# Gathered embeddings, causal attention and a routed expert MLP over eight batches

A Trainium2 kernel in raw Bass, and a series of changes to it. Each change is traced through the code, then its result is given.

Each of the eight batches passes through four overlapping stages: rows of the table are gathered and normalised, queries and keys are prepared, attention runs in 20 chunks (`NS`), and the MLP follows. All five engines walk the same schedule of iterations `b` from -2 to 8 with 20 steps each; `on(b)` selects which stages are live, and `T_EVENTS`, `F_EVENTS` and `MAX_AT` fix the work on `T`, `F` and `M` in each step. Score banks `S`, `prob` and most per-batch tensors alternate between two buffers, `prob_h` and `prob_l` rotate over three, and the banks `Y`, `M`, `T` and `F` are single and handed on by full and free counts. Most float32r operands are carried as a high part and a low part, the low part being computed by a subtraction, as in `low_part` and `prob_l`. All ordering between engines comes from semaphores whose targets, the set-up counts aside, are computed from `b`, the step and the position of an event in its list.

## The inputs

The reference program's inputs, by name, type and shape:

~~~text
x: int32 [8, 2048]
L0_tok_ple_table: float32 [32000, 512]
L0_attn_Wq_comp: float32 [64, 64]
L0_attn_Wkv_comp: float32 [64, 64]
L0_attn_Wqc: float32 [64, 48]
L0_attn_Wqr: float32 [64, 16]
L0_attn_Wkc: float32 [64, 48]
L0_attn_Wkr: float32 [64, 16]
L0_attn_Wv: float32 [64, 64]
L0_ffn_route_id: int32 [64]
L0_ffn_Wi: float32 [128, 64]
L0_ffn_bi: float32 [128]
L0_ffn_Wr: float32 [2, 16, 128, 128]
L0_ffn_br: float32 [2, 16, 128]
L0_ffn_Ws: float32 [2, 1, 128, 128]
L0_ffn_bs: float32 [2, 1, 128]
L0_ffn_Wo: float32 [64, 128]
L0_ffn_bo: float32 [64]
~~~

## The kernel

This version passes the check below.

~~~python
from contextlib import ExitStack
import concourse.bass as bass
import numpy as np
from concourse import mybir
from concourse.alu_op_type import AluOpType as ALU
ACT = mybir.ActivationFunctionType
AX = mybir.AxisListType
F32 = mybir.dt.float32
F32R = mybir.dt.float32r
BF16 = mybir.dt.bfloat16
I32 = mybir.dt.int32
P = 128
D = 64
BATCH, SEQ = 8, 2048
VOCAB, HIDDEN = 32000, 512
SLICE = 3
ROPE = 16
HID, N_LAYERS, N_EXPERTS = 128, 2, 16
ROUTED = BATCH * SEQ // 64
EPS = 1e-5
TILES = SEQ // P
QB = 512
BLOCKS = SEQ // QB
TPB = QB // P
EW = N_LAYERS * HID + N_LAYERS
WOW = 96
NEG = -1e30
def attention_chunks():
    chunks = []
    for i in range(BLOCKS):
        for kt in range(0, TPB * i, 2):
            chunks.append((i, [(kt, 0, QB, 0, ""), (kt + 1, 0, QB, QB, "")]))
        k = TPB * i
        chunks.append((i, [(k, 0, 512, 0, "edge"), (k + 1, 128, 384, 512, "edge")]))
        chunks.append((i, [(k + 2, 256, 256, 0, "edge"), (k + 3, 256, 256, 256, "full+edge")]))
    return chunks
CHUNKS = attention_chunks()
NS = len(CHUNKS)
LAST = [max(n for n, ch in enumerate(CHUNKS) if ch[0] == i) for i in range(BLOCKS)]
PBUF = 3
LAG = 2
def max_pieces():
    return [(t, g) for t in range(TILES) for g in range(t // TPB + 1)]
PIECES = max_pieces()
NM = len(PIECES)
T_EVENTS = sorted(
    [(3 * c + 4, 0, "xT", c) for c in range(BLOCKS)]
    + [(3 * c + 5, 0, "proj", c) for c in range(BLOCKS)]
    + [(3 * c + 7, 1, "kT", c) for c in range(BLOCKS)]
    + [(3 * c + 8, 1, "qT", c) for c in range(BLOCKS)]
    + [(s, 1, "mT", c) for c, s in enumerate((12, 16, NS + 2, NS + 10))]
)
NT = len(T_EVENTS)
T_ORDER = [(k, c) for _, _, _, k, c in sorted((s % NS, pt, s >= NS, k, c) for s, pt, k, c in T_EVENTS)]
T_TAIL = [(k, c) for s, _, k, c in T_EVENTS if s >= NS]
MAX_AT = {10: 2, 11: 2, 13: 2, 14: 3, 15: 3}
MAX_AT.update({s: 2 for s in range(16, NS + 10)})
F_EVENTS = sorted(
    [(h // 2, h % 2, "attn", i) for i, h in enumerate((8, 16, 38, 4))]
    + [((h + 2 * j) // 2, h % 2, k, c) for c, h in enumerate((18, 21, 28, 31))
       for j, k in enumerate(("x2T", "in", "mlp0", "mlp1", "out"))])
NF = len(F_EVENTS)
NF0 = 3
F_ORD = {(k, c): n for n, (_, _, k, c) in enumerate(F_EVENTS)}
F_ORD0 = {("attn", i): i for i in range(3)}
def tower_kernel(nc, ids, table, consts, rope, small, wi, wo, wr, ws, brt, bst, bi, bo, route, out):
    table_rows = table.rearrange("v (s d) -> (v s) d", d=D)
    out_v = out.rearrange("b (t p) d -> b p t d", p=P)
    with ExitStack() as ctx:
        def sb(name, shape, dt=F32):
            return ctx.enter_context(nc.sbuf_tensor(name, shape, dt))
        def bank(name, n=1):
            return ctx.enter_context(nc.psum_tensor(name, [P, 512 * n], F32))
        def sem(name):
            return ctx.enter_context(nc.semaphore(name))
        ident = sb("ident", [P, P])[:, :]
        conb = sb("conb", [P, 4 * P], BF16)
        identb, full_edge, edge, edge_q = conb[:, 0:P], conb[:, P:3 * P], conb[:, 2 * P:3 * P], conb[:, 3 * P:4 * P]
        rope_sb = sb("rope_sb", [P, 2, TILES, 2, ROPE])
        wqk = sb("wqk", [P, P])
        wv = sb("wv", [P, P])
        wi_sb = sb("wi_sb", [P, HID])
        wi_h = sb("wi_h", [P, HID], F32R)
        wi_l = sb("wi_l", [P, HID], F32R)
        wo_sb = sb("wo_sb", [P, WOW])
        experts = sb("experts", [P, N_EXPERTS + 1, EW])
        bi_sb = sb("bi_sb", [P, 1])
        bo_sb = sb("bo_sb", [P, D])
        route_i = sb("route_i", [1, 64], I32)
        route_f = sb("route_f", [1, 3, 64])
        route_e = sb("route_e", [1, 64], I32)
        rows_all = sb("rows_all", [P, P + TILES], I32)
        rows_now = sb("rows_now", [P, TILES], I32)
        gate = sb("gate", [P, 1])
        lnc = sb("lnc", [P, 3])
        G = [sb(f"G{n}", [P, TILES, D]) for n in range(2)]
        xn = [sb(f"xn{n}", [P, TILES, D]) for n in range(2)]
        stat = [sb(f"stat{n}", [P, 6, TILES]) for n in range(2)]
        Xs = [sb(f"Xs{n}", [P, TILES, P], F32R) for n in range(2)]
        XT = sb("XT", [P, QB])
        QK = sb("QK", [P, TPB, P])
        rt = sb("rt", [P, 2, TPB, 2, ROPE])
        QKs = sb("QKs", [P, TPB, 4 * D], F32R)
        QT = sb("QT", [P, QB], F32R)
        K1 = [sb(f"K1{n}", [P, SEQ], F32R) for n in range(2)]
        K2 = [sb(f"K2{n}", [P, SEQ], F32R) for n in range(2)]
        Q1 = [sb(f"Q1{n}", [P, SEQ], F32R) for n in range(2)]
        Q2 = [sb(f"Q2{n}", [P, SEQ], F32R) for n in range(2)]
        pm = [sb(f"pm{n}", [P, TPB, BLOCKS]) for n in range(2)]
        nm = [sb(f"nm{n}", [P, TPB]) for n in range(2)]
        mrow = sb("mrow", [TPB, P], F32R)
        prob_h = [sb(f"prob_h{n}", [P, 1024], F32R) for n in range(PBUF)]
        prob_l = [sb(f"prob_l{n}", [P, 1024], F32R) for n in range(PBUF)]
        prob = [sb(f"prob{n}", [P, 1024]) for n in range(2)]
        con = prob[0][:, 0:3 * P]
        sm = prob[1][0:D, 0:448]
        smc = prob[1][0:D, QB:QB + P]
        ids_i = prob[0][:, 3 * P:4 * P].bitcast(I32)
        ids_f = prob[0][:, 4 * P:6 * P].rearrange("p (n t) -> p n t", n=2)
        YS = sb("YS", [P, QB])
        rec = sb("rec", [P, TPB])
        att = sb("att", [P, TPB, D])
        H1 = [sb(f"H1{n}", [P, TILES, D]) for n in range(2)]
        H1b = sb("H1b", [P, TILES, D])
        X2s = sb("X2s", [P, TILES, P], F32R)
        X2T = sb("X2T", [P, QB], F32R)
        hid = [sb(f"hid{n}", [P, QB]) for n in range(3)]
        wexp = [sb(f"wexp{n}", [P, 2, EW]) for n in range(2)]
        O = [sb(f"O{n}", [P, TPB, D]) for n in range(2)]
        S = [bank(f"S{n}", 2) for n in range(2)]
        Y = bank("Y")
        M = bank("M")
        T = bank("T")
        F = bank("F")
        ids_in = sem("ids_in")
        load = sem("load")
        load2 = sem("load2")
        ready = sem("ready")
        folded = sem("folded")
        rows_ready = sem("rows_ready")
        gathered = sem("gathered")
        hres_in = sem("hres_in")
        ln_sum = [sem(f"ln_sum{n}") for n in range(2)]
        ln_xc = [sem(f"ln_xc{n}") for n in range(2)]
        ln_var = [sem(f"ln_var{n}") for n in range(2)]
        ln_sq = [sem(f"ln_sq{n}") for n in range(2)]
        ln_x = [sem(f"ln_x{n}") for n in range(2)]
        ln_h = [sem(f"ln_h{n}") for n in range(2)]
        ln_l = [sem(f"ln_l{n}") for n in range(2)]
        ones_in = sem("ones_in")
        turned = sem("turned")
        roped = sem("roped")
        split = sem("split")
        dup = [sem(f"dup{n}") for n in range(2)]
        mrow_in = sem("mrow_in")
        nm_ready = sem("nm_ready")
        s_full = sem("s_full")
        ph_ready, p_ready = sem("ph_ready"), sem("p_ready")
        pl_dve, pl_pool = sem("pl_dve"), sem("pl_pool")
        p_used = sem("p_used")
        y_free = sem("y_free")
        m_full, m_free = sem("m_full"), sem("m_free")
        t_full, t_free = sem("t_full"), sem("t_free")
        f_full, f_free = sem("f_full"), sem("f_free")
        h1_done = sem("h1_done")
        h1b_ready = sem("h1b_ready")
        w_in = [sem(f"w_in{n}") for n in range(2)]
        out_dma = [sem(f"out_dma{n}") for n in range(2)]
        def due(n):
            return not isinstance(n, int) or n > 0
        def t_at(k, c, b):
            tail = (k, c) in T_TAIL
            if isinstance(b, int) and b == 0 and not tail:
                return [o for o in T_ORDER if o not in T_TAIL].index((k, c))
            n = T_ORDER.index((k, c))
            if isinstance(b, int) and b == BATCH - 1 and tail:
                n = T_TAIL.index((k, c))
            return NT * (b + tail) - len(T_TAIL) + n
        def f_at(k, c, it):
            if isinstance(it, int) and it == 0:
                return F_ORD0[k, c]
            n = F_ORD[k, c]
            if isinstance(it, int) and it == BATCH and k != "attn":
                n -= sum(1 for i in range(3) if F_ORD["attn", i] < n)
            return NF * it + (NF0 - NF) + n
        def piece_at(step, tail):
            s = step + NS * tail
            if s not in MAX_AT:
                return []
            first = sum(n for x, n in MAX_AT.items() if x < s)
            return list(range(first, first + MAX_AT[s]))
        def lagging(b, par, s, lag):
            return (b, par, s - lag) if s >= lag else (b - 1, 1 - par, s - lag + NS)
        def exists(b):
            return not isinstance(b, int) or 0 <= b < BATCH
        def cut(s):
            _, parts = CHUNKS[s]
            width = parts[-1][3] + parts[-1][2]
            return width, width * 5 // 8
        def iteration(step_of, b, par):
            for s in range(NS):
                step_of(b, par, s)
        def run(eng, prologue, step_of):
            prologue()
            for b in (-2, -1, 0):
                iteration(step_of, b, b % 2)
            with eng.Fori(0, 3) as j:
                iteration(step_of, j * 2 + 1, 1)
                iteration(step_of, j * 2 + 2, 0)
            for b in (7, 8):
                iteration(step_of, b, b % 2)
        def on(b):
            if not isinstance(b, int):
                return True, True, True, True
            return 0 <= b < BATCH, 0 < b <= BATCH, -1 <= b < BATCH - 1, b < BATCH - 2
        block = ctx.enter_context(nc.Block())
        @block.sync
        def _(sp):
            def prologue():
                sp.dma_start(ids_i, ids).then_inc(ids_in, 16)
                sp.dma_start(ident, consts[:, 0:P]).then_inc(load, 16)
                sp.dma_start(con, consts[:, P:4 * P]).then_inc(load, 16)
                sp.dma_start(sm, small).then_inc(load, 16)
                sp.dma_start(rope_sb[:, :, :, :, :], rope).then_inc(load, 16)
                sp.dma_start(wi_sb[:, :], wi).then_inc(load, 16)
                sp.dma_start(route_i[:, :], route).then_inc(load2, 16)
                sp.dma_start(bi_sb[:, :], bi).then_inc(load2, 16)
                sp.dma_start(bo_sb[:, :], bo).then_inc(load2, 16)
                sp.dma_start(experts[:, N_EXPERTS, 0:2 * HID], ws).then_inc(load2, 16)
                sp.dma_start(experts[:, N_EXPERTS, 2 * HID:EW], bst).then_inc(load2, 16)
                sp.dma_start(experts[:, 0:N_EXPERTS, 0:2 * HID], wr).then_inc(load2, 16)
                sp.dma_start(experts[:, 0:N_EXPERTS, 2 * HID:EW], brt).then_inc(load2, 16)
                sp.wait_ge(ready, 1)
                sp.dma_start(wo_sb[:, 0:D], wo).then_inc(load2, 16)
            def step(b, par, s):
                attends, before, prepares, _ = on(b)
                if s == 0 and isinstance(b, int) and b == 0:
                    sp.wait_ge(ready, 4)
                if s == 13 and prepares:
                    if isinstance(b, int):
                        sp.wait_ge(gathered, 256 * (b + 2))
                    if due(b):
                        sp.wait_ge(h1b_ready, b)
                    sp.dma_start(H1[1 - par][:, :, :], G[1 - par][:, :, :]).then_inc(hres_in, 16)
                for (ev, _, k, c) in T_EVENTS:
                    if ev == s and prepares:
                        nb = b + 1
                        cols = slice(QB * c, QB * c + QB)
                        if k == "kT":
                            sp.wait_ge(t_free, t_at("kT", c, nb) + 1)
                            sp.dma_start(K2[1 - par][0:D, cols].bitcast(F32),
                                         K1[1 - par][0:D, cols].bitcast(F32)).then_inc(dup[c % 2], 16)
                        if k == "qT":
                            sp.wait_ge(t_free, t_at("qT", c, nb) + 1)
                            for dst, src in ((Q1[1 - par][0:D, cols], QT[D:P, :]), (Q1[1 - par][D:P, cols], QT[D:P, :]),
                                             (Q2[1 - par][0:D, cols], QT[0:D, :])):
                                sp.dma_start(dst.bitcast(F32), src.bitcast(F32)).then_inc(dup[c % 2], 16)
                    tail = ev - NS == s and attends
                    if (ev == s and prepares or tail) and k == "mT":
                        nb, q = (b, par) if tail else (b + 1, 1 - par)
                        sp.wait_ge(t_free, t_at("mT", c, nb) + 1)
                        sp.dma_start(Q2[q][D:D + 1, QB * c:QB * c + QB].bitcast(F32),
                                     mrow[:, :].bitcast(F32)).then_inc(mrow_in, 16)
                for (ev, _, k, c) in F_EVENTS:
                    if k == "x2T" and s == ev - 2 and before:
                        if c >= 2:
                            sp.wait_ge(f_free, f_at("mlp1", c - 2, b) + 1)
                        for r in range(2):
                            e = sp.value_load(route_e[0:1, bass.ds(8 * (b - 1) + 2 * c + r, 1)],
                                              min_val=0, max_val=N_EXPERTS)
                            sp.dma_start(wexp[c % 2][:, r, :], experts[:, bass.ds(e, 1), :].rearrange(
                                "p a n -> p (a n)")).then_inc(w_in[c % 2], 16)
                    if k == "out" and s == ev and before:
                        sp.wait_ge(f_free, f_at("out", c, b) + 1)
                        sp.dma_start(out_v[bass.ds(b - 1, 1), :, TPB * c:TPB * c + TPB, :].rearrange(
                            "a p t d -> (a p) t d"), O[c % 2][:, :, :]).then_inc(out_dma[c % 2], 16)
            run(sp, prologue, step)
            for n in range(2):
                sp.wait_ge(out_dma[n], 16 * (2 * BATCH + 1))
        @block.gpsimd
        def _(pool):
            def prologue():
                nc.gpsimd.memset(gate[:, :], 0.0)
                for n, x in enumerate((1.0 / D, EPS, -0.5)):
                    nc.gpsimd.memset(lnc[:, n:n + 1], x)
                nc.gpsimd.drain()
            def centre(n, src):
                p, st = nc.gpsimd, stat[n]
                p.tensor_tensor(st[:, 1, :], st[:, 0, :], lnc[:, 0:1].broadcast_to([P, TILES]), ALU.mult)
                p.drain()
                p.tensor_tensor(xn[n][:, :, :], src, st[:, 1, :].unsqueeze(2).broadcast_to([P, TILES, D]),
                                ALU.subtract).then_inc(ln_xc[n], 1)
            def normalise(n):
                p, st = nc.gpsimd, stat[n]
                for row, op in ((2, ALU.mult), (3, ALU.add), (4, ALU.pow)):
                    p.tensor_tensor(st[:, row + 1, :], st[:, row, :],
                                    lnc[:, row - 2:row - 1].broadcast_to([P, TILES]), op)
                    p.drain()
                p.tensor_tensor(xn[n][:, :, :], xn[n][:, :, :],
                                st[:, 5, :].unsqueeze(2).broadcast_to([P, TILES, D]), ALU.mult).then_inc(ln_x[n], 1)
            def step(b, par, s):
                attends, before, prepares, looks = on(b)
                lb, _, ls = lagging(b, par, s, 1)
                if exists(lb):
                    width, w = cut(ls)
                    pool.wait_ge(p_ready, NS * lb + ls + 1)
                    nc.gpsimd.tensor_tensor(prob_l[ls % PBUF][:, w:width], prob[ls % 2][:, w:width],
                                            prob_h[ls % PBUF][:, w:width].bitcast(F32),
                                            ALU.subtract).then_inc(pl_pool, 1)
                if s == 17 and looks:
                    pool.wait_ge(ln_sum[0], b + 3)
                    centre(0, G[par][:, :, :])
                if s == 19 and looks:
                    pool.wait_ge(ln_var[0], b + 3)
                    normalise(0)
                for (ev, _, k, c) in T_EVENTS:
                    if k == "proj" and ev == s and prepares:
                        nb = b + 1
                        pool.wait_ge(t_free, t_at("proj", c, nb) + 1)
                        r = QK[:, :, :].rearrange("p t (a d) -> p t a d", a=2)[:, :, :, D - ROPE:D]
                        cos, sin = (rope_sb[:, n, TPB * c:TPB * c + TPB] for n in range(2))
                        for half in range(2):
                            nc.gpsimd.tensor_tensor(rt[:, 1, :, :, half::2], r[:, :, :, 1 - half::2],
                                                    sin[:, :, :, half::2], ALU.mult)
                        nc.gpsimd.tensor_tensor(rt[:, 0], r, cos, ALU.mult).then_inc(turned, 1)
                        pool.wait_ge(turned, 4 * nb + c + 1)
                        nc.gpsimd.tensor_tensor(r, rt[:, 0], rt[:, 1], ALU.add).then_inc(roped, 1)
                if s == 2 and before:
                    pool.wait_ge(ln_sum[1], b)
                    centre(1, H1[1 - par][:, :, :])
                if s == 5 and before:
                    pool.wait_ge(ln_var[1], b)
                    normalise(1)
                if s == 1 and looks:
                    pool.wait_ge(rows_ready, b + 3)
                    if due(16 * (b + 1)):
                        pool.wait_ge(hres_in, 16 * (b + 1))
                    nc.gpsimd.tensor_tensor(gate[:, :], gate[:, :], gate[:, :], ALU.mult)
                if 1 <= s <= TILES and looks:
                    nc.gpsimd.indirect_dma_start(
                        out=G[par][:, s - 1, :], out_offset=None, in_=table_rows,
                        in_offset=bass.IndirectOffsetOnAxis(ap=rows_now[:, s - 1:s], axis=0),
                    ).then_inc(gathered, 16)
                if s == 12 and before:
                    pool.wait_ge(h1_done, 4 * b)
                    if not isinstance(b, int) or b > 1:
                        pool.wait_ge(f_free, f_at("out", 3, b - 1) + 1)
                    nc.gpsimd.tensor_tensor(H1b[:, :, :], H1[1 - par][:, :, :],
                                            bo_sb[:, :].unsqueeze(1).broadcast_to([P, TILES, D]),
                                            ALU.add).then_inc(h1b_ready, 1)
            run(pool, prologue, step)
        @block.scalar
        def _(act):
            def prologue():
                pass
            def relu(dst, src, bias):
                return nc.scalar.activation(dst, src, ACT.Relu, bias=bias)
            def step(b, par, s):
                attends, before, prepares, looks = on(b)
                if attends:
                    n = NS * b + s
                    i, parts = CHUNKS[s]
                    width = parts[-1][3] + parts[-1][2]
                    act.wait_ge(s_full, n + 1)
                    same = [m for m in range(NS) if m % PBUF == s % PBUF]
                    used = NS * b + s - PBUF + 1 if s >= PBUF else NS * (b - 1) + same[-1] + 1
                    if due(used):
                        act.wait_ge(p_used, used)
                    nc.scalar.activation(prob_h[s % PBUF][:, 0:width], S[s % 2][:, 0:width],
                                         ACT.Exp).then_inc(ph_ready, 1)
                for point in range(2):
                    if point == 1 and attends:
                        if due(n - 1):
                            act.wait_ge(pl_dve, n - 1)
                            act.wait_ge(pl_pool, n - 1)
                        nc.scalar.activation(prob[s % 2][:, 0:width], S[s % 2][:, 0:width],
                                             ACT.Exp).then_inc(p_ready, 1)
                    lb, _, ls = lagging(b, par, s, LAG)
                    if point == 1 and exists(lb) and ls in LAST:
                        act.wait_ge(p_used, NS * lb + ls + 1)
                        nc.scalar.activation(YS[:, :], Y[:, :], ACT.Copy).then_inc(y_free, 1)
                    for (ev, pt, k, c) in T_EVENTS:
                        tail = ev - NS == s and attends
                        if pt != point or not (ev == s and prepares or tail):
                            continue
                        nb, q = (b, par) if tail else (b + 1, 1 - par)
                        act.wait_ge(t_full, t_at(k, c, nb) + 1)
                        cols = slice(QB * c, QB * c + QB)
                        if k == "xT":
                            ins = nc.scalar.activation(XT[:, :], T[:, :], ACT.Copy)
                        if k == "proj":
                            ins = nc.scalar.activation(QK[:, :, :].rearrange("p t n -> p (t n)"), T[:, :], ACT.Copy)
                        if k == "kT":
                            ins = nc.scalar.activation(K1[q][:, cols], T[:, :], ACT.Copy)
                        if k == "qT":
                            if due(64 * (2 * nb + (c + 1) // 2)):
                                act.wait_ge(dup[(c + 1) % 2], 64 * (2 * nb + (c + 1) // 2))
                            ins = nc.scalar.activation(QT[:, :], T[:, :], ACT.Copy)
                        if k == "mT":
                            if due(16 * (4 * nb + c)):
                                act.wait_ge(mrow_in, 16 * (4 * nb + c))
                            ins = nc.scalar.activation(mrow[:, :], T[0:TPB, 0:P], ACT.Copy, scale=-1.0)
                        ins.then_inc(t_free, 1)
                    for (ev, pt, k, c) in F_EVENTS:
                        if pt != point or ev != s or not before or k in ("attn", "out"):
                            continue
                        act.wait_ge(f_full, f_at(k, c, b) + 1)
                        if k == "x2T":
                            ins = nc.scalar.activation(X2T[:, :], F[:, :], ACT.Copy)
                        if k == "in":
                            ins = relu(hid[0][:, :], F[:, :], bi_sb[:, 0:1])
                        if k in ("mlp0", "mlp1"):
                            layer = int(k[3])
                            for r in range(2):
                                ins = relu(hid[layer + 1][:, ROUTED * r:ROUTED * r + ROUTED],
                                           F[:, ROUTED * r:ROUTED * r + ROUTED],
                                           wexp[c % 2][:, r, 2 * HID + layer:2 * HID + layer + 1])
                        ins.then_inc(f_free, 1)
                if s == 2 and prepares:
                    act.wait_ge(ln_x[0], b + 2)
                    if due(NS * b):
                        act.wait_ge(p_used, NS * b)
                    nc.scalar.activation(Xs[1 - par][:, :, 0:D], xn[0][:, :, :], ACT.Copy).then_inc(ln_h[0], 1)
                if s == 3 and before:
                    act.wait_ge(ln_xc[1], b)
                    act.wait_ge(ln_l[0], b + 2 if prepares else BATCH)
                    nc.scalar.activation(xn[0][:, :, :], xn[1][:, :, :], ACT.Square).then_inc(ln_sq[1], 1)
                if s == 7 and before:
                    act.wait_ge(ln_x[1], b)
                    nc.scalar.activation(X2s[:, :, 0:D], xn[1][:, :, :], ACT.Copy).then_inc(ln_h[1], 1)
                if s == 18 and looks:
                    act.wait_ge(ln_xc[0], b + 3)
                    if due(b):
                        act.wait_ge(ln_l[1], b)
                    nc.scalar.activation(xn[1][:, :, :], xn[0][:, :, :], ACT.Square).then_inc(ln_sq[0], 1)
            run(act, prologue, step)
        @block.tensor
        def _(pe):
            def prologue():
                pe.wait_ge(load, 16 * 5)
                pe.wait_ge(ready, 2)
                nc.tensor.matmul(T[:, P:P + D], sm[:, 0:P], sm[:, 256:320], start=True, stop=True)
                nc.tensor.matmul(T[:, P + D:2 * P], sm[:, P:2 * P], sm[:, 320:384], start=True, stop=True)
                nc.tensor.matmul(T[:, 2 * P:2 * P + D], smc[:, :], sm[:, 384:448], start=True,
                                 stop=True).then_inc(folded, 1)
                pe.wait_ge(ready, 3)
            def scores(b, par, s):
                n = NS * b + s
                i, parts = CHUNKS[s]
                if due(n - 1):
                    pe.wait_ge(p_ready, n - 1)
                if s == 0:
                    for d in dup:
                        pe.wait_ge(d, 128 * (b + 1))
                    pe.wait_ge(mrow_in, 16 * (4 * b + 2))
                if s == LAST[1] + 1:
                    pe.wait_ge(mrow_in, 16 * (4 * b + 3))
                if s == LAST[2] + 1:
                    pe.wait_ge(mrow_in, 16 * (4 * b + 4))
                for kt, q0, w, col, mask in parts:
                    dst = S[s % 2][:, col:col + w]
                    qs = slice(QB * i + q0, QB * i + q0 + w)
                    ks = slice(P * kt, P * kt + P)
                    nc.tensor.matmul(dst, K1[par][:, ks], Q1[par][:, qs], start=True, stop=False)
                    ins = nc.tensor.matmul(dst, K2[par][:, ks], Q2[par][:, qs], start=False, stop=not mask)
                    if mask == "edge":
                        ins = nc.tensor.matmul(dst[:, 0:P], identb, edge, start=False, stop=True)
                    if mask == "full+edge":
                        ins = nc.tensor.matmul(dst, identb, full_edge, start=False, stop=True)
                ins.then_inc(s_full, 1)
            def values(b, par, s):
                i, parts = CHUNKS[s]
                first = s == 0 or CHUNKS[s - 1][0] != i
                pe.wait_ge(ph_ready, NS * b + s + 1)
                if s == 0:
                    pe.wait_ge(ones_in, b + 1)
                if first:
                    if due(4 * b + i):
                        pe.wait_ge(y_free, 4 * b + i)
                for low in range(2):
                    if low:
                        pe.wait_ge(pl_dve, NS * b + s + 1)
                        pe.wait_ge(pl_pool, NS * b + s + 1)
                    for n, (kt, q0, w, col, _) in enumerate(parts):
                        last = s in LAST and n == len(parts) - 1 and low == 1
                        ins = nc.tensor.matmul(Y[:, q0:q0 + w], Xs[par][:, kt, :],
                                               (prob_l if low else prob_h)[s % PBUF][:, col:col + w],
                                               start=first and n == 0 and low == 0, stop=last)
                ins.then_inc(p_used, 1)
            def turn(k, c, nb, q):
                at = t_at(k, c, nb)
                if due(at):
                    pe.wait_ge(t_free, at)
                for j in range(TPB):
                    t = TPB * c + j
                    dst = T[:, P * j:P * j + P]
                    if k == "xT":
                        if j == 0 and c == 0:
                            pe.wait_ge(ln_l[0], nb + 1)
                        ins = nc.tensor.transpose(dst, Xs[q][:, t, :].bitcast(F32), ident)
                    if k == "proj":
                        if j == 0:
                            pe.wait_ge(t_free, t_at("xT", c, nb) + 1)
                        ins = nc.tensor.matmul(dst, XT[:, P * j:P * j + P], wqk[:, :], start=True, stop=True)
                    if k == "kT":
                        if j == 0:
                            pe.wait_ge(split, 4 * nb + c + 1)
                        ins = nc.tensor.transpose(dst, QKs[:, j, 2 * D:4 * D].bitcast(F32), ident)
                    if k == "qT":
                        ins = nc.tensor.transpose(dst, QKs[:, j, 0:2 * D].bitcast(F32), ident)
                if k == "mT":
                    pe.wait_ge(nm_ready, 4 * nb + c + 1)
                    ins = nc.tensor.transpose(T[0:TPB, 0:P], nm[c % 2][:, :], ident)
                ins.then_inc(t_full, 1)
            def piece(n, nb, q):
                t, g = PIECES[n]
                c = t // TPB
                if t % TPB == 0 and g == 0:
                    pe.wait_ge(dup[c % 2], 64 * (2 * nb + c // 2 + 1))
                if due(NM * nb + n):
                    pe.wait_ge(m_free, NM * nb + n)
                w = min(QB, P * (t + 1) - QB * g)
                last = g == c
                nc_w = max(w, 2 * P)
                ins = nc.tensor.matmul(M[:, 0:nc_w], Q1[q][:, P * t:P * t + P],
                                       K1[q][:, QB * g:QB * g + nc_w], start=True, stop=not last)
                if last:
                    ins = nc.tensor.matmul(M[:, w - P:w], identb, edge_q, start=False, stop=True)
                ins.then_inc(m_full, 1)
            def mlp(k, c, b):
                if due(f_at(k, c, b)):
                    pe.wait_ge(f_free, f_at(k, c, b))
                if k == "attn":
                    pe.wait_ge(y_free, 4 * b + c + 1 if c < 3 else 4 * b)
                    for j in range(TPB):
                        ins = nc.tensor.matmul(F[:, P * j:P * j + P], YS[:, P * j:P * j + P], wv[:, :],
                                               start=True, stop=True)
                if k == "x2T":
                    if c == 0:
                        pe.wait_ge(ln_l[1], b)
                    for j in range(TPB):
                        ins = nc.tensor.transpose(F[:, P * j:P * j + P], X2s[:, TPB * c + j, :].bitcast(F32), ident)
                if k == "in":
                    pe.wait_ge(f_free, f_at("x2T", c, b) + 1)
                    nc.tensor.matmul(F[:, :], wi_h[:, :], X2T[:, :], start=True, stop=False)
                    ins = nc.tensor.matmul(F[:, :], wi_l[:, :], X2T[:, :], start=False, stop=True)
                if k in ("mlp0", "mlp1"):
                    layer = int(k[3])
                    pe.wait_ge(f_free, f_at("in" if layer == 0 else "mlp0", c, b) + 1)
                    if layer == 0:
                        pe.wait_ge(w_in[c % 2], 32 * (2 * (b - 1) + c // 2 + 1))
                    for r in range(2):
                        cols = slice(ROUTED * r, ROUTED * r + ROUTED)
                        ins = nc.tensor.matmul(F[:, cols], wexp[c % 2][:, r, HID * layer:HID * layer + HID],
                                               hid[layer][:, cols], start=True, stop=True)
                if k == "out":
                    pe.wait_ge(f_free, f_at("mlp1", c, b) + 1)
                    for j in range(TPB):
                        ins = nc.tensor.matmul(F[:, P * j:P * j + WOW], hid[2][:, P * j:P * j + P],
                                               wo_sb[:, :], start=True, stop=True)
                ins.then_inc(f_full, 1)
            def step(b, par, s):
                attends, before, prepares, _ = on(b)
                if s == 0 and isinstance(b, int) and b == 0:
                    pe.wait_ge(ready, 4)
                if attends:
                    scores(b, par, s)
                todo = [(n, b + 1, 1 - par) for n in piece_at(s, 0)] if prepares else []
                todo += [(n, b, par) for n in piece_at(s, 1)] if attends else []
                half = (len(todo) + 1) // 2
                for point in range(2):
                    if point == 1:
                        lb, lpar, ls = lagging(b, par, s, LAG)
                        if exists(lb):
                            values(lb, lpar, ls)
                    now = todo[half:] if point else todo[:half]
                    if now:
                        piece(*now.pop(0))
                    for (ev, pt, k, c) in T_EVENTS:
                        if pt == point and ev == s and prepares:
                            turn(k, c, b + 1, 1 - par)
                        if pt == point and ev - NS == s and attends:
                            turn(k, c, b, par)
                    if now:
                        piece(*now.pop(0))
                    for (ev, pt, k, c) in F_EVENTS:
                        if pt == point and ev == s and (attends if k == "attn" and c < 3 else before):
                            mlp(k, c, b)
            run(pe, prologue, step)
        @block.vector
        def _(dve):
            def prologue():
                v = nc.vector
                dve.wait_ge(ids_in, 16)
                v.tensor_copy(ids_f[:, 0, :], ids_i[:, :])
                v.memset(rows_all[:, P:P + TILES].bitcast(F32), 0.0)
                v.drain()
                v.tensor_scalar(ids_f[:, 1, :], ids_f[:, 0, :], 0.0, float(VOCAB), ALU.is_lt, ALU.mult)
                v.drain()
                v.tensor_tensor(ids_f[:, 0, :], ids_f[:, 0, :], ids_f[:, 1, :], ALU.add)
                v.drain()
                v.tensor_scalar(ids_f[:, 0, :], ids_f[:, 0, :], 0.0, float(VOCAB - 1), ALU.max, ALU.min)
                v.drain()
                v.tensor_scalar(rows_all[:, 0:P], ids_f[:, 0, :], float(HIDDEN // D), float(SLICE), ALU.mult, ALU.add)
                v.drain()
                v.tensor_copy(rows_now[:, :], rows_all[:, 0:TILES]).then_inc(rows_ready, 1)
                v.memset(wo_sb[:, :], 0.0).then_inc(ready, 1)
                v.memset(wv[:, :], 0.0)
                dve.wait_ge(load, 16 * 5)
                v.tensor_scalar(smc[:, 0:D], sm[:, P:P + D], sm[:, P + D - 1:P + D], None, ALU.subtract)
                v.drain()
                v.tensor_copy(smc[:, D:P], smc[:, 0:D]).then_inc(ready, 1)
                v.tensor_copy(conb[:, 0:P], ident)
                v.tensor_copy(conb[:, P:4 * P], con)
                v.tensor_copy(wi_h[:, :], wi_sb[:, :])
                v.drain()
                v.tensor_tensor(wi_l[:, :], wi_sb[:, :], wi_h[:, :].bitcast(F32), ALU.subtract)
                dve.wait_ge(folded, 1)
                v.tensor_scalar(wqk[:, 0:D], T[:, P:P + D], D ** -0.5, None, ALU.mult)
                v.tensor_copy(wqk[:, D:P], T[:, P + D:2 * P])
                v.tensor_copy(wv[:, 0:D], T[:, 2 * P:2 * P + D])
                v.tensor_copy(wv[:, D:D + 1], ident[:, D - 1:D]).then_inc(ready, 1)
                for n in range(2):
                    v.memset(O[n][:, :, :], 0.0).then_inc(out_dma[n], 16)
                for q in (K2[0], Q2[0], K2[1], Q2[1]):
                    v.memset(q[D:P, :].bitcast(F32), 0.0)
                v.drain()
                for n in range(2):
                    v.memset(K2[n][D:D + 1, :].bitcast(F32), 1.0)
            def mlp_weights():
                v = nc.vector
                dve.wait_ge(load2, 16 * 8)
                for layer in range(N_LAYERS):
                    w = experts[:, N_EXPERTS, HID * layer:HID * layer + HID]
                    v.tensor_tensor(w, w, ident, ALU.add)
                v.drain()
                v.tensor_tensor(experts[:, 0:N_EXPERTS, :], experts[:, 0:N_EXPERTS, :],
                                experts[:, N_EXPERTS:N_EXPERTS + 1, :].broadcast_to([P, N_EXPERTS, EW]), ALU.add)
                v.tensor_copy(route_f[:, 0], route_i[:, :])
                v.drain()
                v.tensor_scalar(route_f[:, 1], route_f[:, 0], 0.0, None, ALU.is_ge)
                v.tensor_scalar(route_f[:, 2], route_f[:, 0], float(N_EXPERTS - 1), None, ALU.is_le)
                v.drain()
                v.tensor_tensor(route_f[:, 1], route_f[:, 1], route_f[:, 2], ALU.mult)
                v.tensor_scalar(route_f[:, 0], route_f[:, 0], -1.0, float(N_EXPERTS), ALU.max, ALU.min)
                v.drain()
                v.tensor_scalar(route_f[:, 0], route_f[:, 0], float(-N_EXPERTS), None, ALU.add)
                v.drain()
                v.tensor_tensor(route_f[:, 0], route_f[:, 0], route_f[:, 1], ALU.mult)
                v.drain()
                v.tensor_scalar(route_e[:, :], route_f[:, 0], float(N_EXPERTS), None, ALU.add).then_inc(ready, 1)
            def sums(n, which, src):
                nc.vector.tensor_reduce(stat[n][:, 2 * which, :], src, AX.X, ALU.add).then_inc(
                    (ln_sum if which == 0 else ln_var)[n], 1)
            def low_part(n, xs):
                nc.vector.tensor_tensor(xs[:, :, D:P], xn[n][:, :, :], xs[:, :, 0:D].bitcast(F32),
                                        ALU.subtract).then_inc(ln_l[n], 1)
            def reduce_piece(n, nb):
                t, g = PIECES[n]
                c = t // TPB
                w = min(QB, P * (t + 1) - QB * g)
                dve.wait_ge(m_full, NM * nb + n + 1)
                nc.vector.tensor_reduce(pm[c % 2][:, t % TPB, g:g + 1], M[:, 0:w], AX.X, ALU.max).then_inc(m_free, 1)
                if t % TPB == TPB - 1 and g == c:
                    nc.vector.drain()
                    nc.vector.tensor_reduce(nm[c % 2][:, :], pm[c % 2][:, :, 0:c + 1], AX.X, ALU.max).then_inc(nm_ready, 1)
                    nc.vector.drain()
            def step(b, par, s):
                v = nc.vector
                attends, before, prepares, looks = on(b)
                if s == 1 and isinstance(b, int) and b == -1:
                    mlp_weights()
                if s == 0 and looks and not (isinstance(b, int) and b == -2):
                    if due(256 * (b + 2)):
                        dve.wait_ge(gathered, 256 * (b + 2))
                    v.tensor_copy(rows_now[:, :], rows_all[:, bass.ds(TILES * (b + 2), TILES)]).then_inc(rows_ready, 1)
                if s == 3 and prepares:
                    dve.wait_ge(ln_h[0], b + 2)
                    low_part(0, Xs[1 - par])
                if s == 8 and before:
                    dve.wait_ge(ln_h[1], b)
                    low_part(1, X2s)
                if s == 17 and looks:
                    dve.wait_ge(gathered, 256 * (b + 3))
                    sums(0, 0, G[par][:, :, :])
                if s == 19 and looks:
                    dve.wait_ge(ln_sq[0], b + 3)
                    sums(0, 1, xn[1][:, :, :])
                todo = [(n, b + 1) for n in piece_at(s, 0)] if prepares else []
                todo += [(n, b) for n in piece_at(s, 1)] if attends else []
                half = (len(todo) + 1) // 2
                for point in range(2):
                    for one in (todo[half:] if point else todo[:half]):
                        reduce_piece(*one)
                    lb, _, ls = lagging(b, par, s, 1)
                    if point == 0 and exists(lb):
                        _, w = cut(ls)
                        dve.wait_ge(p_ready, NS * lb + ls + 1)
                        v.tensor_tensor(prob_l[ls % PBUF][:, 0:w], prob[ls % 2][:, 0:w],
                                        prob_h[ls % PBUF][:, 0:w].bitcast(F32),
                                        ALU.subtract).then_inc(pl_dve, 1)
                    for (ev, pt, k, c) in T_EVENTS:
                        if point == 0 or not prepares:
                            continue
                        if k == "proj" and ev + 1 == s:
                            dve.wait_ge(roped, 4 * (b + 1) + c + 1)
                            if c > 0:
                                dve.wait_ge(t_full, t_at("qT", c - 1, b + 1) + 1)
                            v.tensor_copy(QKs[:, :, D:3 * D], QK[:, :, :])
                            v.drain()
                            low = QKs[:, :, :].rearrange("p t (f d) -> p t f d", f=4)[:, :, 0:4:3, :]
                            high = QKs[:, :, D:3 * D].rearrange("p t (a d) -> p t a d", a=2)
                            v.tensor_tensor(low, QK[:, :, :].rearrange("p t (a d) -> p t a d", a=2),
                                            high.bitcast(F32), ALU.subtract).then_inc(split, 1)
                        if k == "qT" and c == 3 and ev == s:
                            dve.wait_ge(t_full, t_at("xT", 3, b + 1) + 1)
                            v.memset(Xs[1 - par][:, :, D - 1:D].bitcast(F32), 1.0)
                            v.memset(Xs[1 - par][:, :, P - 1:P].bitcast(F32), 0.0).then_inc(ones_in, 1)
                    for (ev, pt, k, c) in F_EVENTS:
                        if pt != point or ev != s:
                            continue
                        if k == "attn" and (attends if c < 3 else before):
                            hb, q = (b, par) if c < 3 else (b - 1, 1 - par)
                            tiles = slice(TPB * c, TPB * c + TPB)
                            dve.wait_ge(f_full, f_at(k, c, b) + 1)
                            dve.wait_ge(hres_in, 16 * (hb + 1))
                            f = F[:, :].rearrange("p (t n) -> p t n", n=P)
                            v.reciprocal(rec[:, :].unsqueeze(2), f[:, :, D:D + 1])
                            v.drain()
                            v.tensor_tensor(att[:, :, :], f[:, :, 0:D], rec[:, :].unsqueeze(2).broadcast_to([P, TPB, D]),
                                            ALU.mult).then_inc(f_free, 1)
                            v.drain()
                            v.tensor_tensor(H1[q][:, tiles, :], att[:, :, :], H1[q][:, tiles, :],
                                            ALU.add).then_inc(h1_done, 1)
                        if k == "out" and before:
                            dve.wait_ge(f_full, f_at(k, c, b) + 1)
                            dve.wait_ge(h1b_ready, b)
                            dve.wait_ge(out_dma[c % 2], 16 * (2 * (b - 1) + c // 2 + 1))
                            f = F[:, :].rearrange("p (t n) -> p t n", n=P)
                            v.tensor_tensor(O[c % 2][:, :, :], f[:, :, 0:D], H1b[:, TPB * c:TPB * c + TPB, :],
                                            ALU.add).then_inc(f_free, 1)
                if s == 2 and before:
                    v.drain()
                    sums(1, 0, H1[1 - par][:, :, :])
                if s == 4 and before:
                    dve.wait_ge(ln_sq[1], b)
                    sums(1, 1, xn[0][:, :, :])
            run(dve, prologue, step)
_DTYPES = {"float32": F32, "int32": I32}
def shape_constants():
    k, q = np.arange(P)[:, None], np.arange(P)[None, :]
    edge = np.where(k > q, np.float32(NEG), np.float32(0))
    full = np.full((P, P), NEG, np.float32)
    consts = np.concatenate([np.eye(P, dtype=np.float32), full, edge, edge.T], axis=1)
    half = ROPE // 2
    theta = np.float32(1.0) / np.float32(10000.0) ** (np.arange(half, dtype=np.float32) / np.float32(half))
    angle = (np.arange(SEQ, dtype=np.float32)[:, None] * theta[None, :]).astype(np.float32)
    sin, cos = np.sin(angle), np.cos(angle)
    cos2 = np.repeat(cos, 2, axis=1)
    sin2 = np.stack([-sin, sin], axis=-1).reshape(SEQ, ROPE)
    tabs = np.stack([cos2, sin2]).reshape(2, TILES, P, 1, ROPE)
    tabs = np.broadcast_to(tabs, (2, TILES, P, 2, ROPE)).transpose(2, 0, 1, 3, 4)
    return np.ascontiguousarray(consts, np.float32), np.ascontiguousarray(tabs, np.float32)
def kernel(**inputs):
    import concourse.bacc as _bacc
    from concourse.bass_utils import run_bass_kernel_spmd as _run
    a = {k: np.asarray(v) for k, v in inputs.items()}
    at, ff = "L0_attn_", "L0_ffn_"
    consts, rope = shape_constants()
    wq, wkv = a[at + "Wq_comp"].T, a[at + "Wkv_comp"].T
    small = np.concatenate([wq, wq, wkv, wkv, a[at + "Wqc"], a[at + "Wqr"], a[at + "Wkc"], a[at + "Wkr"],
                            a[at + "Wv"]], axis=1)
    wit = a[ff + "Wi"].T
    arrays = {
        "ids": a["x"].reshape(P, P).T,
        "table": a["L0_tok_ple_table"],
        "consts": consts,
        "rope": rope,
        "small": small,
        "wi": np.concatenate([wit, wit], axis=0),
        "wo": a[ff + "Wo"].T,
        "wr": a[ff + "Wr"].transpose(3, 1, 0, 2).reshape(P, N_EXPERTS, N_LAYERS * HID),
        "ws": a[ff + "Ws"][:, 0].transpose(2, 0, 1).reshape(P, N_LAYERS * HID),
        "brt": a[ff + "br"].transpose(2, 1, 0),
        "bst": a[ff + "bs"][:, 0].T,
        "bi": a[ff + "bi"].reshape(P, 1),
        "bo": np.broadcast_to(a[ff + "bo"], (P, D)),
        "route": a[ff + "route_id"].reshape(1, 64),
    }
    nc = _bacc.Bacc("TRN2", target_bir_lowering=False, num_devices=1)
    feeds, args = {}, []
    for name, v in arrays.items():
        v = np.ascontiguousarray(v)
        feeds[f"in_{name}"] = v
        args.append(nc.dram_tensor(f"in_{name}", v.shape, _DTYPES[v.dtype.name], kind="ExternalInput").ap())
    args.append(nc.dram_tensor("out_0", (BATCH, SEQ, D), F32, kind="ExternalOutput").ap())
    tower_kernel(nc, *args)
    r = _run(nc, [feeds], core_ids=[0])
    return r.results[0]["out_0"]
~~~

## The check

Each version is built for the chip and then run in the instruction-level simulator with its race detector on. The run must end, and the outputs must be finite and agree with the reference within bounds. A version can fail by a data race (a PSUM bank conflict among them), a semaphore race, a deadlock, NaN or inf, wrong values, a read of memory that it has not written, or a refusal by the build. The simulator fills memory that was never written with NaN and refuses most reads of bytes that still belong to an earlier tile.

## Change 1, to the kernel above

~~~diff
--- before.py
+++ after.py
@@ -53,7 +53,7 @@
 NT = len(T_EVENTS)
 T_ORDER = [(k, c) for _, _, _, k, c in sorted((s % NS, pt, s >= NS, k, c) for s, pt, k, c in T_EVENTS)]
 T_TAIL = [(k, c) for s, _, k, c in T_EVENTS if s >= NS]
-MAX_AT = {10: 2, 11: 2, 13: 2, 14: 3, 15: 3}
+MAX_AT = {10: 2, 11: 2, 12: 1, 13: 2, 14: 2, 15: 3}
 MAX_AT.update({s: 2 for s in range(16, NS + 10)})
 F_EVENTS = sorted(
     [(h // 2, h % 2, "attn", i) for i, h in enumerate((8, 16, 38, 4))]
@@ -196,7 +196,7 @@
         def cut(s):
             _, parts = CHUNKS[s]
             width = parts[-1][3] + parts[-1][2]
-            return width, width * 5 // 8
+            return width, width * 11 // 16
         def iteration(step_of, b, par):
             for s in range(NS):
                 step_of(b, par, s)
@@ -298,6 +298,9 @@
                     p.drain()
                 p.tensor_tensor(xn[n][:, :, :], xn[n][:, :, :],
                                 st[:, 5, :].unsqueeze(2).broadcast_to([P, TILES, D]), ALU.mult).then_inc(ln_x[n], 1)
+            def low_part(n, xs):
+                nc.gpsimd.tensor_tensor(xs[:, :, D:P], xn[n][:, :, :], xs[:, :, 0:D].bitcast(F32),
+                                        ALU.subtract).then_inc(ln_l[n], 1)
             def step(b, par, s):
                 attends, before, prepares, looks = on(b)
                 lb, _, ls = lagging(b, par, s, 1)
@@ -307,6 +310,12 @@
                     nc.gpsimd.tensor_tensor(prob_l[ls % PBUF][:, w:width], prob[ls % 2][:, w:width],
                                             prob_h[ls % PBUF][:, w:width].bitcast(F32),
                                             ALU.subtract).then_inc(pl_pool, 1)
+                if s == 2 and prepares:
+                    pool.wait_ge(ln_h[0], b + 2)
+                    low_part(0, Xs[1 - par])
+                if s == 7 and before:
+                    pool.wait_ge(ln_h[1], b)
+                    low_part(1, X2s)
                 if s == 17 and looks:
                     pool.wait_ge(ln_sum[0], b + 3)
                     centre(0, G[par][:, :, :])
@@ -423,15 +432,12 @@
                     nc.scalar.activation(Xs[1 - par][:, :, 0:D], xn[0][:, :, :], ACT.Copy).then_inc(ln_h[0], 1)
                 if s == 3 and before:
                     act.wait_ge(ln_xc[1], b)
-                    act.wait_ge(ln_l[0], b + 2 if prepares else BATCH)
                     nc.scalar.activation(xn[0][:, :, :], xn[1][:, :, :], ACT.Square).then_inc(ln_sq[1], 1)
-                if s == 7 and before:
+                if s == 6 and before:
                     act.wait_ge(ln_x[1], b)
                     nc.scalar.activation(X2s[:, :, 0:D], xn[1][:, :, :], ACT.Copy).then_inc(ln_h[1], 1)
                 if s == 18 and looks:
                     act.wait_ge(ln_xc[0], b + 3)
-                    if due(b):
-                        act.wait_ge(ln_l[1], b)
                     nc.scalar.activation(xn[1][:, :, :], xn[0][:, :, :], ACT.Square).then_inc(ln_sq[0], 1)
             run(act, prologue, step)
         @block.tensor
@@ -652,9 +658,6 @@
             def sums(n, which, src):
                 nc.vector.tensor_reduce(stat[n][:, 2 * which, :], src, AX.X, ALU.add).then_inc(
                     (ln_sum if which == 0 else ln_var)[n], 1)
-            def low_part(n, xs):
-                nc.vector.tensor_tensor(xs[:, :, D:P], xn[n][:, :, :], xs[:, :, 0:D].bitcast(F32),
-                                        ALU.subtract).then_inc(ln_l[n], 1)
             def reduce_piece(n, nb):
                 t, g = PIECES[n]
                 c = t // TPB
@@ -674,12 +677,6 @@
                     if due(256 * (b + 2)):
                         dve.wait_ge(gathered, 256 * (b + 2))
                     v.tensor_copy(rows_now[:, :], rows_all[:, bass.ds(TILES * (b + 2), TILES)]).then_inc(rows_ready, 1)
-                if s == 3 and prepares:
-                    dve.wait_ge(ln_h[0], b + 2)
-                    low_part(0, Xs[1 - par])
-                if s == 8 and before:
-                    dve.wait_ge(ln_h[1], b)
-                    low_part(1, X2s)
                 if s == 17 and looks:
                     dve.wait_ge(gathered, 256 * (b + 3))
                     sums(0, 0, G[par][:, :, :])
~~~

The change moves `low_part` from the Vector engine to Pool, drops the scalar engine's `ln_l` waits, issues the `X2s` copy one step earlier, and re-spaces `MAX_AT` and `cut`. Two things are to be checked: whether each `ACT.Square` still overwrites `xn[0]` or `xn[1]` only after `low_part` has read it, and whether every `piece` in the new `MAX_AT` finds its `dup` count reachable.

Pool calls `low_part(0, Xs[1 - par])` at `s == 2` ahead of `centre(1, ...)` in the same step, and `centre` runs `p.drain()` before the `tensor_tensor` that raises `ln_xc[1]`. The Trainium skill's page "PSUM — Partial Sum Buffer" states that a drain waits for the engine to go fully idle. The step-3 `Square` waits for `ln_xc[1]` at `b`, so `xn[0]` has been read. `low_part(1, X2s)` at step 7 precedes the drain in `centre(0, ...)` at step 17, whose `ln_xc[0]` the step-18 `Square` awaits before writing `xn[1]`.

`MAX_AT` still places 12 pieces before step 16 and 40 in all. Each block `c` adds 64 to `dup[c % 2]`, the last 48 from its "qT" DMAs at steps 8, 11, 14 and 17. The first pieces of the blocks are 0, 4, 12 and 24, and they fall at steps 10, 12, 16 and 22, each behind its own "qT". Every `dup` target is reachable, and `cut` gives both engines the same split column.

Verdict: it passes the check.

Result: the version passed the check.

## Change 2, to the kernel above

This one passes the check and is taken as given; a later change starts from it.

~~~diff
--- before.py
+++ after.py
@@ -719,8 +719,8 @@
                     for (ev, pt, k, c) in F_EVENTS:
                         if pt != point or ev != s:
                             continue
-                        if k == "attn" and (attends if c < 3 else before):
-                            hb, q = (b, par) if c < 3 else (b - 1, 1 - par)
+                        if k == "attn" and (attends if c < NF0 else before):
+                            hb, q = (b, par) if c < NF0 else (b - 1, 1 - par)
                             tiles = slice(TPB * c, TPB * c + TPB)
                             dve.wait_ge(f_full, f_at(k, c, b) + 1)
                             dve.wait_ge(hres_in, 16 * (hb + 1))
~~~

## Change 3, to the kernel above

~~~diff
--- before.py
+++ after.py
@@ -423,7 +423,6 @@
                     nc.scalar.activation(Xs[1 - par][:, :, 0:D], xn[0][:, :, :], ACT.Copy).then_inc(ln_h[0], 1)
                 if s == 3 and before:
                     act.wait_ge(ln_xc[1], b)
-                    act.wait_ge(ln_l[0], b + 2 if prepares else BATCH)
                     nc.scalar.activation(xn[0][:, :, :], xn[1][:, :, :], ACT.Square).then_inc(ln_sq[1], 1)
                 if s == 7 and before:
                     act.wait_ge(ln_x[1], b)
~~~

The change removes the scalar engine's wait on `ln_l[0]` before the step-3 `ACT.Square` that writes `xn[0]`. Two things are to be checked: whether the remaining wait on `ln_xc[1]` orders that write after the Vector engine's `low_part(0, Xs[1 - par])` has read `xn[0]`, and whether the `Square` still reads `xn[1]` only after `centre(1, ...)` has written it.

The Vector engine ends step 2 with `sums(1, 0, H1[1 - par][:, :, :])` and opens step 3 with `low_part(0, Xs[1 - par])`, which reads `xn[0]` once `ln_h[0]` reaches `b + 2`. Pool's `centre(1, ...)` waits for `ln_sum[1]`, which that `sums` call raises, and then raises `ln_xc[1]`. Count `b` of `ln_xc[1]` therefore covers Vector work through `sums`, one instruction short of `low_part`.

The scalar engine's other step-3 waits reach no further. `pl_dve` at `n - 1` is 20b + 2, raised in Vector step 2, and `p_used` for chunk 1 rests on that same count. From b = 1, the first iteration with both `before` and `prepares`, nothing orders the `Square` into `xn[0]` behind the read in `low_part`.

On the read side, `ln_xc[1]` is attached to the `tensor_tensor` that writes `xn[1]`, so `Square` reads finished data there. The unordered write of `xn[0]` remains, and it can replace values that `low_part` still has to subtract from.

Verdict: it fails with a data race.

Result: the version failed with a data race.

~~~text
RaceCondition: Single-core race (core 0)
WRITE(xn0) without proper synchronization with prior op READ(xn0) which is DVE instruction #178, but this WRITE is only synchronized with DVE instructions through #177.
Prior Instruction I-6189 : DVE TensorTensor wait:S[ln_h0]>=R[DVE_tmp_6114] out=[dt.float32r@Xs0_set+64:[[2048, 128], [128, 16], [1, 64]]] in=[dt.float32@xn0_set:[[1024, 128], [1, 1024]], dt.float32@Xs0_set:[[2048, 128], [128, 16], [1, 64]]] op=AluOpType.subtract  update:S[ln_l0]++1
Current Instruction I-2059 : ACT Activation wait:S[ln_xc1]>=R[Activation_tmp_1988] out=[dt.float32@xn0_set:[[1024, 128], [1, 1024]]] in=[dt.float32@xn1_set:[[1024, 128], [1, 1024]], 0, 1, 0] func=ActivationFunctionType.Square  update:S[ln_sq1]++1
~~~

## Change 4, on top of change 1

~~~diff
--- before.py
+++ after.py
@@ -432,12 +432,15 @@
                     nc.scalar.activation(Xs[1 - par][:, :, 0:D], xn[0][:, :, :], ACT.Copy).then_inc(ln_h[0], 1)
                 if s == 3 and before:
                     act.wait_ge(ln_xc[1], b)
+                    act.wait_ge(ln_l[0], b + 2 if prepares else BATCH)
                     nc.scalar.activation(xn[0][:, :, :], xn[1][:, :, :], ACT.Square).then_inc(ln_sq[1], 1)
-                if s == 6 and before:
+                if s == 7 and before:
                     act.wait_ge(ln_x[1], b)
                     nc.scalar.activation(X2s[:, :, 0:D], xn[1][:, :, :], ACT.Copy).then_inc(ln_h[1], 1)
                 if s == 18 and looks:
                     act.wait_ge(ln_xc[0], b + 3)
+                    if due(b):
+                        act.wait_ge(ln_l[1], b)
                     nc.scalar.activation(xn[1][:, :, :], xn[0][:, :, :], ACT.Square).then_inc(ln_sq[0], 1)
             run(act, prologue, step)
         @block.tensor
~~~

The change restores the scalar engine's two `ln_l` waits and returns its `X2s` copy to step 7, while `low_part` stays on Pool. Two things are to be checked: whether Pool's step-7 wait on `ln_h[1]` can be met without the scalar engine needing later Pool work, and whether Pool's `ln_l` increments reach `b + 2`, `BATCH` and `b` where they are awaited.

The scalar engine's `X2s` copy closes its step 7. Ahead of it stand `pl_pool` at `n - 1` = 20b + 6, raised by Pool step 6 on chunk 5; `p_used` for chunk 5, whose `values` need that same count; the "kT" 0 data, which rests on `roped` from Pool step 5; and `ln_x[1]`, raised by `normalise(1)` in Pool step 5. Pool's step 7 first serves chunk 6, whose `p_ready` comes from scalar step 6, and then waits for `ln_h[1]`. Everything the copy needs from Pool precedes that wait, so no circle forms.

`low_part(0, ...)` runs at `s == 2` for b = -1 to 6. It leaves `ln_l[0]` at `b + 2`, and eight calls give 8, which is `BATCH`, the target used at b = 7 and 8. It needs only `ln_h[0]` from scalar step 2, before the step-3 wait. `low_part(1, X2s)` runs for b = 1 to 8 and leaves `ln_l[1]` at `b` in step 7, before the step-18 wait; `due(b)` omits that wait for b of 0 or less.

Verdict: it passes the check.

Result: the version passed the check.

## Change 5, on top of change 2

~~~diff
--- before.py
+++ after.py
@@ -56,13 +56,13 @@
 MAX_AT = {10: 2, 11: 2, 13: 2, 14: 3, 15: 3}
 MAX_AT.update({s: 2 for s in range(16, NS + 10)})
 F_EVENTS = sorted(
-    [(h // 2, h % 2, "attn", i) for i, h in enumerate((8, 16, 38, 4))]
-    + [((h + 2 * j) // 2, h % 2, k, c) for c, h in enumerate((18, 21, 28, 31))
+    [(h // 2, h % 2, "attn", i) for i, h in enumerate((8, 16, 2, 4))]
+    + [(min(h + 2 * j, 2 * NS - 1) // 2, min(h + 2 * j, 2 * NS - 1) % 2, k, c) for c, h in enumerate((19, 22, 29, 32))
        for j, k in enumerate(("x2T", "in", "mlp0", "mlp1", "out"))])
 NF = len(F_EVENTS)
-NF0 = 3
+NF0 = 2
 F_ORD = {(k, c): n for n, (_, _, k, c) in enumerate(F_EVENTS)}
-F_ORD0 = {("attn", i): i for i in range(3)}
+F_ORD0 = {("attn", i): i for i in range(NF0)}
 def tower_kernel(nc, ids, table, consts, rope, small, wi, wo, wr, ws, brt, bst, bi, bo, route, out):
     table_rows = table.rearrange("v (s d) -> (v s) d", d=D)
     out_v = out.rearrange("b (t p) d -> b p t d", p=P)
@@ -181,7 +181,7 @@
                 return F_ORD0[k, c]
             n = F_ORD[k, c]
             if isinstance(it, int) and it == BATCH and k != "attn":
-                n -= sum(1 for i in range(3) if F_ORD["attn", i] < n)
+                n -= sum(1 for i in range(NF0) if F_ORD["attn", i] < n)
             return NF * it + (NF0 - NF) + n
         def piece_at(step, tail):
             s = step + NS * tail
@@ -531,7 +531,7 @@
                 if due(f_at(k, c, b)):
                     pe.wait_ge(f_free, f_at(k, c, b))
                 if k == "attn":
-                    pe.wait_ge(y_free, 4 * b + c + 1 if c < 3 else 4 * b)
+                    pe.wait_ge(y_free, 4 * b + c + 1 if c < NF0 else 4 * b + c - 3)
                     for j in range(TPB):
                         ins = nc.tensor.matmul(F[:, P * j:P * j + P], YS[:, P * j:P * j + P], wv[:, :],
                                                start=True, stop=True)
@@ -584,7 +584,7 @@
                     if now:
                         piece(*now.pop(0))
                     for (ev, pt, k, c) in F_EVENTS:
-                        if pt == point and ev == s and (attends if k == "attn" and c < 3 else before):
+                        if pt == point and ev == s and (attends if k == "attn" and c < NF0 else before):
                             mlp(k, c, b)
             run(pe, prologue, step)
         @block.vector
@@ -674,12 +674,6 @@
                     if due(256 * (b + 2)):
                         dve.wait_ge(gathered, 256 * (b + 2))
                     v.tensor_copy(rows_now[:, :], rows_all[:, bass.ds(TILES * (b + 2), TILES)]).then_inc(rows_ready, 1)
-                if s == 3 and prepares:
-                    dve.wait_ge(ln_h[0], b + 2)
-                    low_part(0, Xs[1 - par])
-                if s == 8 and before:
-                    dve.wait_ge(ln_h[1], b)
-                    low_part(1, X2s)
                 if s == 17 and looks:
                     dve.wait_ge(gathered, 256 * (b + 3))
                     sums(0, 0, G[par][:, :, :])
@@ -693,6 +687,9 @@
                     for one in (todo[half:] if point else todo[:half]):
                         reduce_piece(*one)
                     lb, _, ls = lagging(b, par, s, 1)
+                    if point == 0 and s == 3 and prepares:
+                        dve.wait_ge(ln_h[0], b + 2)
+                        low_part(0, Xs[1 - par])
                     if point == 0 and exists(lb):
                         _, w = cut(ls)
                         dve.wait_ge(p_ready, NS * lb + ls + 1)
@@ -739,6 +736,9 @@
                             f = F[:, :].rearrange("p (t n) -> p t n", n=P)
                             v.tensor_tensor(O[c % 2][:, :, :], f[:, :, 0:D], H1b[:, TPB * c:TPB * c + TPB, :],
                                             ALU.add).then_inc(f_free, 1)
+                if s == 8 and before:
+                    dve.wait_ge(ln_h[1], b)
+                    low_part(1, X2s)
                 if s == 2 and before:
                     v.drain()
                     sums(1, 0, H1[1 - par][:, :, :])
~~~

The change defers "attn" 2 to the next iteration's step 1, sets `NF0` to 2, shifts the MLP events, and repositions both `low_part` calls within the Vector engine's step. Two things are to be checked: whether `YS` keeps block 2 until that "attn" has read it, and whether `f_at` matches the issue order on `F` in the first, middle and last iterations.

"attn" 2 of batch b - 1 reads `YS` at step 1, point 0, of iteration b, after `y_free` reaches `4 * b + c - 3` = 4b - 1, the count of block 2's copy at step 13. The next write of `YS` is block 3's copy at step 1, point 1, which waits for `p_used` at 20b. That increment is on the last matmul of `values` for chunk 19, issued at point 1 behind the "attn" matmuls. The Trainium skill's page "TensorE: Matmul & The Clock Gate" states that matmuls start and end in program order, so block 2 has been read.

On `F`, iteration 0 issues "attn" 0 and 1 as events 0 and 1. Iterations 1 to 7 issue all 24, starting at 24b - 22, with "attn" 2 and 3 first. Iteration 8 starts at 170 = 2 + 7 * 24 and omits "attn" 0 and 1; the subtraction over `range(NF0)` takes "x2T" 0 from 4 to 2. The Vector engine selects by the same `NF0`, and each moved `low_part` still raises its `ln_l` once per iteration.

Verdict: it passes the check.

Result: the version passed the check.

## Change 6, on top of change 5

~~~diff
--- before.py
+++ after.py
@@ -38,6 +38,7 @@
 NS = len(CHUNKS)
 LAST = [max(n for n, ch in enumerate(CHUNKS) if ch[0] == i) for i in range(BLOCKS)]
 PBUF = 3
+DVE_ALONE = (5, 6)
 LAG = 2
 def max_pieces():
     return [(t, g) for t in range(TILES) for g in range(t // TPB + 1)]
@@ -196,7 +197,9 @@
         def cut(s):
             _, parts = CHUNKS[s]
             width = parts[-1][3] + parts[-1][2]
-            return width, width * 5 // 8
+            return width, width if s in DVE_ALONE else width * 5 // 8
+        def by_pool(b, s):
+            return (NS - len(DVE_ALONE)) * b + sum(1 for m in range(s + 1) if m not in DVE_ALONE)
         def iteration(step_of, b, par):
             for s in range(NS):
                 step_of(b, par, s)
@@ -301,7 +304,7 @@
             def step(b, par, s):
                 attends, before, prepares, looks = on(b)
                 lb, _, ls = lagging(b, par, s, 1)
-                if exists(lb):
+                if exists(lb) and ls not in DVE_ALONE:
                     width, w = cut(ls)
                     pool.wait_ge(p_ready, NS * lb + ls + 1)
                     nc.gpsimd.tensor_tensor(prob_l[ls % PBUF][:, w:width], prob[ls % 2][:, w:width],
@@ -372,7 +375,7 @@
                     if point == 1 and attends:
                         if due(n - 1):
                             act.wait_ge(pl_dve, n - 1)
-                            act.wait_ge(pl_pool, n - 1)
+                            act.wait_ge(pl_pool, by_pool(b, s - 2) if s >= 2 else by_pool(b - 1, s - 2 + NS))
                         nc.scalar.activation(prob[s % 2][:, 0:width], S[s % 2][:, 0:width],
                                              ACT.Exp).then_inc(p_ready, 1)
                     lb, _, ls = lagging(b, par, s, LAG)
@@ -480,7 +483,7 @@
                 for low in range(2):
                     if low:
                         pe.wait_ge(pl_dve, NS * b + s + 1)
-                        pe.wait_ge(pl_pool, NS * b + s + 1)
+                        pe.wait_ge(pl_pool, by_pool(b, s))
                     for n, (kt, q0, w, col, _) in enumerate(parts):
                         last = s in LAST and n == len(parts) - 1 and low == 1
                         ins = nc.tensor.matmul(Y[:, q0:q0 + w], Xs[par][:, kt, :],
~~~

The change gives the Vector engine the whole `prob_l` subtraction for chunks 5 and 6, skips Pool there, and computes `pl_pool` targets with `by_pool`. Two things are to be checked: whether `by_pool` equals Pool's increments at both waits, including the wrap to `b - 1`, and whether `cut` makes the Vector engine write every `prob_l` column that `values` reads for those chunks.

Pool serves 18 of the 20 chunks, so it adds 18 to `pl_pool` per batch. `by_pool(b, s)` is 18b plus the served chunks through `s`: 18b + 5 for s = 4, 5 and 6, 18b + 6 for s = 7, 18b + 18 for s = 19. `values` thus waits for exactly the increments made through its chunk. The scalar engine reuses `prob[s % 2]` after chunk s - 2; at s = 0 and 1 the targets are `by_pool(b - 1, 18)` = 18b - 1 and `by_pool(b - 1, 19)` = 18b, and `due(n - 1)` omits both at b = 0. At s = 7 and 8 the reader to outlast is the Vector engine, covered by `pl_dve` at 20b + 6 and 20b + 7.

`cut` returns `w` equal to `width`, which is 512 for chunk 5 and 1024 for chunk 6, and the Vector engine writes `0:w`. `values` reads 0:256 and 256:512, then 0:512 and 512:1024, after `pl_dve` reaches `NS * b + s + 1`. Every low column it reads has been written.

Verdict: it passes the check.

Result: the version passed the check.
